# A change to a kernel

A Trainium2 kernel in Tile for eight cores. Each change is traced through the code before it is run; then its result is given, and at the end why.

## The inputs

From the reference program:

~~~python
kernel_name = 'mk_seq_preln_d1_jaxref_r8_60642f'
_drawn_inputs = setup_float32
def setup_float32(seed: int=0):
    np.random.seed(seed)
    _w = jnp.asarray
    def _L0_attn_setup():
        import jax, jax.numpy as jnp
        import numpy as np
        COSINE_SIM_SCALE = 8.0
        LN_EPS = 1e-05
        HEADS = 8
        def _l2norm(t, eps=1e-12):
            return t * jax.lax.rsqrt(jnp.sum(t * t, axis=-1, keepdims=True) + eps)
        key = jax.random.key(0)
        k1, k2, k3 = jax.random.split(key, 3)
        b, n, dim = (2, 256, 128)
        inner = 64
        return {'x': jax.random.normal(k1, (b, n, dim), dtype=jnp.float32), 'ln_w': jnp.ones((dim,), dtype=jnp.float32), 'ln_b': jnp.zeros((dim,), dtype=jnp.float32), 'w_qkv': jax.random.normal(k2, (dim, 3 * inner), dtype=jnp.float32) * 0.02, 'w_out': jax.random.normal(k3, (inner, dim), dtype=jnp.float32) * 0.02}
    _L0_attn_in = _L0_attn_setup()
    def _L0_ffn_setup():
        import jax, jax.numpy as jnp
        import numpy as np
        D, H, O, E, TOPK = (128, 512, 128, 8, 2)
        B, S = (4, 128)
        key = jax.random.key(0)
        ks = jax.random.split(key, 12)
        std = 0.02
        return {'hidden_states': jax.random.normal(ks[0], (B, S, D), dtype=jnp.float32), 'norm_weight': jnp.ones((D,), dtype=jnp.float32), 'router_w': jax.random.normal(ks[1], (E, D), dtype=jnp.float32) * std, 'sw1': jax.random.normal(ks[2], (D, H), dtype=jnp.float32) * (1.0 / np.sqrt(D)), 'sb1': jnp.zeros((H,), dtype=jnp.float32), 'sw2': jax.random.normal(ks[3], (H, O), dtype=jnp.float32) * (1.0 / np.sqrt(H)), 'sb2': jnp.zeros((O,), dtype=jnp.float32), 'ew1': jax.random.normal(ks[4], (E, D, H), dtype=jnp.float32) * (1.0 / np.sqrt(D)), 'eb1': jnp.zeros((E, H), dtype=jnp.float32), 'ew2': jax.random.normal(ks[5], (E, H, O), dtype=jnp.float32) * (1.0 / np.sqrt(H)), 'eb2': jnp.zeros((E, O), dtype=jnp.float32)}
    _L0_ffn_in = _L0_ffn_setup()
    _d = {'L0_attn_x': _L0_attn_in['x'], 'L0_attn_ln_w': _L0_attn_in['ln_w'], 'L0_attn_ln_b': _L0_attn_in['ln_b'], 'L0_attn_w_qkv': _L0_attn_in['w_qkv'], 'L0_attn_w_out': _L0_attn_in['w_out'], 'L0_ffn_norm_weight': _L0_ffn_in['norm_weight'], 'L0_ffn_router_w': _L0_ffn_in['router_w'], 'L0_ffn_sw1': _L0_ffn_in['sw1'], 'L0_ffn_sb1': _L0_ffn_in['sb1'], 'L0_ffn_sw2': _L0_ffn_in['sw2'], 'L0_ffn_sb2': _L0_ffn_in['sb2'], 'L0_ffn_ew1': _L0_ffn_in['ew1'], 'L0_ffn_eb1': _L0_ffn_in['eb1'], 'L0_ffn_ew2': _L0_ffn_in['ew2'], 'L0_ffn_eb2': _L0_ffn_in['eb2']}
    _x0 = _d['L0_attn_x']
    _d['L0_attn_x'] = jax.random.normal(jax.random.fold_in(jax.random.key(0), 1), (32, 256, 128), dtype=_x0.dtype)
    del _x0
    return _d
def setup_float32(seed=0):
    import zlib
    import numpy as np
    out = dict(_drawn_inputs(seed))
    spreads = {'L0_attn_ln_w': (1.0, 0.2),
     'L0_attn_ln_b': (0.0, 0.277),
     'L0_ffn_norm_weight': (1.0, 0.2),
     'L0_ffn_sb1': (0.0, 0.1),
     'L0_ffn_sb2': (0.0, 0.1),
     'L0_ffn_eb1': (0.0, 0.1),
     'L0_ffn_eb2': (0.0, 0.1)}
    factors = {}
    for name, (base, spread) in spreads.items():
        noise = np.random.default_rng([zlib.crc32(name.encode()), seed]).standard_normal(out[name].shape)
        drawn = base * np.exp(spread * noise) if base else spread * noise
        out[name] = jnp.asarray(drawn.astype(out[name].dtype))
    for name, factor in factors.items():
        out[name] = (out[name] * factor).astype(out[name].dtype)
    return out
def setup_inputs():
    return {k: jnp.asarray(v).astype(jnp.bfloat16) for k, v in setup_float32(0).items()}
~~~

## The kernel

This version passes the check below.

~~~python
from concourse import mybir
from concourse.masks import make_identity
ACT = mybir.ActivationFunctionType
ALU = mybir.AluOpType
AX = mybir.AxisListType
F32 = mybir.dt.float32
BF = mybir.dt.bfloat16
def input_shard_spec():
    return {"L0_attn_x": (("core_a", "core_b", "hbm"), None, None)}
def kernel(tc, ins, outs):
    nc = tc.nc
    out = outs[0]
    x_d = ins["L0_attn_x"]
    P, D, H, E, NB = 128, 128, 512, 8, 4
    NE = E + 1
    EPS = 1e-5
    import contextlib
    with contextlib.ExitStack() as st:
        cp = st.enter_context(tc.sbuf_pool(name="const", bufs=1))
        wk = st.enter_context(tc.sbuf_pool(name="work", bufs=4))
        hp = st.enter_context(tc.sbuf_pool(name="hid", bufs=4))
        dp = st.enter_context(tc.tile_pool(name="dram", bufs=2, space=mybir_dram()))
        ps_s = st.enter_context(tc.psum_pool(name="ps_s", bufs=2))
        ps_a = st.enter_context(tc.psum_pool(name="ps_a", bufs=2))
        ps_h = st.enter_context(tc.psum_pool(name="ps_h", bufs=2))
        ps_y = st.enter_context(tc.psum_pool(name="ps_y", bufs=2))
        nc.scalar.preload_act_table_set("natural_log_exp_and_others")
        x_sb = cp.tile([P, NB, 2, D], BF, name="x_sb")
        rows = cp.tile([3 + E, D], BF, name="rows")
        wqkv = cp.tile([D, 192], BF, name="wqkv")
        w1r = cp.tile([D, NE, H], BF, name="w1r")
        w2 = cp.tile([P, NE, 4, D], BF, name="w2")
        wout = cp.tile([P, D], BF, name="wout")
        b1 = cp.tile([1, NE, H], BF, name="b1")
        b2 = cp.tile([P, D], BF, name="b2")
        ident = cp.tile([P, P], BF, name="ident")
        make_identity(nc, ident[:])
        nc.sync.dma_start(out=x_sb[:, 0, :, :], in_=x_d[0, :, :].rearrange("(t p) d -> p t d", p=P))
        for i, n in enumerate(("L0_attn_ln_w", "L0_attn_ln_b", "L0_ffn_norm_weight")):
            nc.scalar.dma_start(out=rows[i:i + 1, :], in_=ins[n][:].unsqueeze(0))
        nc.scalar.dma_start(out=rows[3:, :], in_=ins["L0_ffn_router_w"][:, :])
        nc.scalar.preload_act_table_set("natural_log_exp_and_others")
        nc.sync.dma_start(out=wqkv[:], in_=ins["L0_attn_w_qkv"][:, :])
        nc.sync.dma_start(out=x_sb[:, 1:4, :, :].rearrange("p b t d -> p (b t) d"),
                          in_=x_d[1:4, :, :].rearrange("b (t p) d -> p (b t) d", p=P))
        nc.sync.dma_start(out=w1r[:, 0, :], in_=ins["L0_ffn_sw1"][:, :])
        nc.sync.dma_start(out=b1[:, 0, :], in_=ins["L0_ffn_sb1"][:].unsqueeze(0))
        nc.sync.dma_start(out=b1[:, 1:NE, :], in_=ins["L0_ffn_eb1"][:, :].unsqueeze(0))
        for e in range(0, E, 2):
            nc.sync.dma_start(out=w1r[:, 1 + e:3 + e, :], in_=ins["L0_ffn_ew1"][e:e + 2, :, :].rearrange("e d h -> d e h"))
        nc.gpsimd.memset(wout[:], 0.0)
        nc.gpsimd.memset(b2[:], 0.0)
        nc.sync.dma_start(out=wout[0:64, :], in_=ins["L0_attn_w_out"][:, :])
        nc.sync.dma_start(out=w2[:, 0, :, :], in_=ins["L0_ffn_sw2"][:, :].rearrange("(p c) o -> p c o", c=4))
        for e in range(0, E, 4):
            nc.sync.dma_start(out=w2[:, 1 + e:5 + e, :, :],
                              in_=ins["L0_ffn_ew2"][e:e + 4, :, :].rearrange("e (p c) o -> p e c o", c=4))
        epsc = cp.tile([P, 3], F32, name="epsc")
        nc.gpsimd.memset(epsc[:, 0:1], EPS * EPS)
        nc.gpsimd.memset(epsc[:, 1:2], 1e-12)
        nc.gpsimd.memset(epsc[:, 2:3], 1e-8 * EPS)
        onesd = cp.tile([1, P], BF, name="onesd")
        nc.gpsimd.memset(onesd[:], 1.0 / D)
        qkp, vaug, combp, onp = [], [], [], []
        for i in range(NB):
            qkp.append(cp.tile([P, 2, 2, 8, 32], BF, name=f"qkp{i}"))
            vaug.append(cp.tile([P, 2, 8, 9], BF, name=f"vaug{i}"))
            combp.append(cp.tile([P, 2, P], BF, name=f"combp{i}"))
            onp.append(cp.tile([P, 2, P], BF, name=f"onp{i}"))
        for i in range(NB):
            eng = nc.vector if i == 0 else nc.gpsimd
            eng.memset(qkp[i][:], 0.0)
            eng.memset(qkp[i][:, :, 0, :, 8:9], -1.0)
            eng.memset(qkp[i][:, :, 1, :, 8:9], 1.0)
            eng.memset(vaug[i][:, :, :, 8:9], 1.0)
        nc.sync.dma_start(out=b2[0:E, :], in_=ins["L0_ffn_eb2"][:, :])
        nc.sync.dma_start(out=b2[E:E + 1, :], in_=ins["L0_ffn_sb2"][:].unsqueeze(0))
        for i in range(NB):
            nc.gpsimd.memset(onp[i][:], 0.0)
            nc.gpsimd.memset(combp[i][:], 0.0)
            nc.gpsimd.memset(combp[i][:, :, E:E + 1], 1.0)
        rev = cp.tile([P, E], F32, name="rev")
        for e in range(E):
            nc.gpsimd.memset(rev[:, e:e + 1], float(E - e))
        cols_ps = ps_a.tile([P, 12], BF, name="cols_ps", tag="a")
        nc.tensor.transpose(cols_ps[:, 0:3 + E], rows[:], ident[0:3 + E, 0:3 + E])
        colf = cp.tile([P, 3 + E], F32, name="colf")
        nc.vector.tensor_copy(out=colf[:], in_=cols_ps[:, 0:3 + E])
        lnw, lnb, nw = colf[:, 0:1], colf[:, 1:2], colf[:, 2:3]
        cT = cp.tile([P, P], BF, name="cT")
        nc.vector.tensor_scalar(cT[:], ident[:], -1.0 / D, nw, ALU.add, ALU.mult)
        cTf = cp.tile([P, P], F32, name="cTf")
        nc.vector.tensor_scalar(cTf[:], ident[:], -1.0 / D, nw, ALU.add, ALU.mult)
        rhl = cp.tile([P, 2, E], BF, name="rhl")
        def router():
            rC_ps = ps_a.tile([P, E], F32, name="rC_ps", tag="a")
            nc.tensor.matmul(rC_ps[:], cTf[:], colf[:, 3:3 + E], start=True, stop=True)
            nc.vector.tensor_copy(out=rhl[:, 0, :], in_=rC_ps[:])
            nc.vector.tensor_tensor(rhl[:, 1, :], rC_ps[:], rhl[:, 0, :], ALU.subtract)
        router()
        w1 = cp.tile([D, NE, 4, P], BF, name="w1")
        def prep():
            for e in range(NE):
                ps = ps_h.tile([P, H], F32, name="w1ps", tag="h")
                nc.tensor.matmul(ps[:], cT[:], w1r[:, e, :], start=True, stop=False)
                nc.tensor.matmul(ps[:], onesd[:], b1[:, e, :], start=False, stop=True)
                nc.scalar.copy(w1[:, e, :, :], ps[:].rearrange("d (p c) -> d c p", c=4))
                yield 1.0
        every = cp.tile([P, NB, 8, 2 * D], BF, name="every")
        mine = cp.tile([P, NB, 2, D], BF, name="mine")
        revb = rev[:].unsqueeze(1).to_broadcast([P, 2, E])
        state = [dict() for _ in range(NB)]
        def attn(b):
            s = state[b]
            i = b
            st6 = wk.tile([P, 2, 6], F32, name="st6")
            mv = wk.tile([P, 2, 2], F32, name="mv")
            for t in range(2):
                nc.vector.bn_stats(st6[:, t, :], x_sb[:, b, t, :])
                nc.vector.bn_aggr(mv[:, t, :], st6[:, t, :])
            rs1 = wk.tile([P, 2], F32, name="rs1")
            nc.scalar.activation(rs1[:], mv[:, :, 1], ACT.Ln, bias=epsc[:, 0:1], scale=1.0 + EPS)
            nc.scalar.activation(rs1[:], rs1[:], ACT.Exp, scale=-0.5)
            xn = wk.tile([P, 2, D], BF, name="xn")
            for t in range(2):
                eng = nc.vector if b == 0 else nc.gpsimd
                eng.tensor_scalar(xn[:, t, :], x_sb[:, b, t, :], mv[:, t, 0:1], rs1[:, t:t + 1], ALU.subtract, ALU.mult)
            yield 1.6
            xT_ps = ps_a.tile([P, 2, P], BF, name="xT_ps", tag="a")
            for t in range(2):
                nc.tensor.transpose(xT_ps[:, t, :], xn[:, t, :], ident[:])
            xT = wk.tile([P, 2, P], BF, name="xT")
            nc.vector.tensor_scalar(xT[:], xT_ps[:], lnw, lnb, ALU.mult, ALU.add)
            yield 0.7
            qkv_ps = ps_a.tile([P, 2, 192], F32, name="qkv_ps", tag="a")
            for t in range(2):
                nc.tensor.matmul(qkv_ps[:, t, :], xT[:, t, :], wqkv[:], start=True, stop=True)
            sq = wk.tile([P, 2, P], F32, name="sq")
            nc.scalar.activation(sq[:], qkv_ps[:, :, 0:128], ACT.Square)
            nc.scalar.copy(vaug[i][:, :, :, 0:8], qkv_ps[:, :, 128:192].rearrange("p t (h d) -> p t h d", d=8))
            ss = wk.tile([P, 32], F32, name="ss")
            nc.vector.tensor_reduce(ss[:], sq[:].rearrange("p t (g d) -> p (t g) d", d=8), AX.X, ALU.add)
            nc.scalar.activation(ss[:], ss[:], ACT.Ln, bias=epsc[:, 1:2])
            nc.scalar.activation(ss[:], ss[:], ACT.Exp, scale=-0.5)
            for t in range(2):
                nc.vector.tensor_tensor(
                    qkp[i][:, t, :, :, 0:8].rearrange("p q h d -> p (q h) d"),
                    qkv_ps[:, t, 0:128].rearrange("p (g d) -> p g d", d=8),
                    ss[:, t * 16:(t + 1) * 16].unsqueeze(2).to_broadcast([P, 16, 8]), ALU.mult)
        def attn2(b):
            s = state[b]
            i = b
            qT_ps = ps_a.tile([P, 2, 2, 256], BF, name="qT_ps", tag="a")
            for t in range(2):
                for q in range(2):
                    for g in range(2):
                        nc.tensor.transpose(
                            qT_ps[:, q, g, t * 128:(t + 1) * 128],
                            qkp[i][:, t, q, g * 4:(g + 1) * 4, :].rearrange("p h d -> p (h d)"), ident[:])
            qT = wk.tile([P, 2, 2, 256], BF, name="qT")
            nc.vector.tensor_copy(out=qT[:, :, 0, :], in_=qT_ps[:, :, 0, :])
            nc.scalar.copy(qT[:, :, 1, :], qT_ps[:, :, 1, :])
            yield 1.3
            pT0 = wk.tile([P, 4, 2, 256], BF, name="pT0")
            pT1 = wk.tile([P, 4, 2, 128], BF, name="pT1")
            for r in range(4):
                s0 = ps_s.tile([P, 2, 256], F32, name="s0", tag="s")
                for g in range(2):
                    nc.tensor.matmul(s0[:, g, :], qT[32 * r:32 * r + 32, 1, g, 0:128], qT[32 * r:32 * r + 32, 0, g, :],
                                     start=True, stop=True, tile_position=(32 * r, 0))
                nc.scalar.activation(pT0[:, r, :, :], s0[:], ACT.Exp, scale=8.0)
                yield 0.5
            nc.gpsimd.affine_select(out=pT0[:, :, :, 0:128], in_=pT0[:, :, :, 0:128], pattern=[[0, 8], [1, 128]],
                                    compare_op=ALU.is_ge, fill=0.0, base=0, channel_multiplier=-1)
            for r in range(4):
                s1 = ps_s.tile([P, 2, 128], F32, name="s1", tag="s")
                for g in range(2):
                    nc.tensor.matmul(s1[:, g, :], qT[32 * r:32 * r + 32, 1, g, 128:256], qT[32 * r:32 * r + 32, 0, g, 128:256],
                                     start=True, stop=True, tile_position=(32 * r, 0))
                nc.scalar.activation(pT1[:, r, :, :], s1[:], ACT.Exp, scale=8.0)
                yield 0.3
            nc.gpsimd.affine_select(out=pT1[:], in_=pT1[:], pattern=[[0, 8], [1, 128]],
                                    compare_op=ALU.is_ge, fill=0.0, base=0, channel_multiplier=-1)
            yield 1.2
            o_ps = ps_a.tile([P, 2, 8, 9], F32, name="o_ps", tag="a")
            for r in range(4):
                for g in range(2):
                    h = g * 4 + r
                    nc.tensor.matmul(o_ps[:, 0, h, :], pT0[:, r, g, 0:128], vaug[i][:, 0, h, :], start=True, stop=True)
                    nc.tensor.matmul(o_ps[:, 1, h, :], pT0[:, r, g, 128:256], vaug[i][:, 0, h, :], start=True, stop=False)
                    nc.tensor.matmul(o_ps[:, 1, h, :], pT1[:, r, g, :], vaug[i][:, 1, h, :], start=False, stop=True)
            rec = wk.tile([P, 2, 8], F32, name="rec")
            nc.vector.reciprocal(rec[:], o_ps[:, :, :, 8])
            nc.vector.tensor_tensor(onp[i][:, :, 0:64].rearrange("p t (h d) -> p t h d", d=8), o_ps[:, :, :, 0:8],
                                    rec[:].unsqueeze(3).to_broadcast([P, 2, 8, 8]), ALU.mult)
            yield 1.3
            oT_ps = ps_a.tile([P, 2, P], BF, name="oT_ps", tag="a")
            for t in range(2):
                nc.tensor.transpose(oT_ps[:, t, :], onp[i][:, t, :], ident[:])
            oT = wk.tile([P, 2, P], BF, name="oT")
            nc.vector.tensor_copy(out=oT[:], in_=oT_ps[:])
            yield 0.7
            pr = ps_a.tile([P, 2, D], F32, name="pr", tag="a")
            for t in range(2):
                nc.tensor.matmul(pr[:, t, :], oT[:, t, :], wout[:], start=True, stop=True)
            x1 = cp.tile([P, 2, D], F32, name=f"x1_{b}")
            nc.vector.tensor_tensor(x1[:], pr[:], x_sb[:, b, :, :], ALU.add)
            s["x1"] = x1
            st6 = wk.tile([P, 2, 6], F32, name="st6b")
            mv = wk.tile([P, 2, 2], F32, name="mvb")
            for t in range(2):
                nc.vector.bn_stats(st6[:, t, :], x1[:, t, :])
                nc.vector.bn_aggr(mv[:, t, :], st6[:, t, :])
            rs2 = wk.tile([P, 2], F32, name="rs2")
            nc.scalar.activation(rs2[:], mv[:, :, 1], ACT.Ln, bias=epsc[:, 2:3], scale=1.0 + 1e-8)
            nc.scalar.activation(rs2[:], rs2[:], ACT.Exp, scale=-0.5)
            cc = wk.tile([P, 2], F32, name="cc")
            nc.vector.scalar_tensor_tensor(cc[:], mv[:, :, 0], -1.0, rs2[:], ALU.mult, ALU.mult)
            nc.vector.tensor_scalar(cc[:], cc[:], 1.0, None, ALU.add)
            vf = wk.tile([P, 2, D], F32, name="vf")
            vhl = wk.tile([P, 2, 2, D], BF, name="vhl")
            for t in range(2):
                nc.vector.tensor_scalar(vhl[:, 0, t, :], x1[:, t, :], rs2[:, t:t + 1], cc[:, t:t + 1], ALU.mult, ALU.add)
                nc.gpsimd.tensor_scalar(vf[:, t, :], x1[:, t, :], rs2[:, t:t + 1], cc[:, t:t + 1], ALU.mult, ALU.add)
            nc.gpsimd.tensor_tensor(vhl[:, 1, :, :], vf[:], vhl[:, 0, :, :], ALU.subtract)
            yield 2.5
            vT = wk.tile([P, 2, 256], BF, name="vT")
            for q in range(2):
                vT_ps = ps_a.tile([P, 2, P], BF, name="vT_ps", tag="a")
                for t in range(2):
                    nc.tensor.transpose(vT_ps[:, t, :], vhl[:, q, t, :], ident[:])
                nc.vector.tensor_copy(out=vT[:, q, :], in_=vT_ps[:].rearrange("p t f -> p (t f)"))
            s["vT"] = vT
            yield 0.7
            lg = ps_a.tile([P, 2, E], F32, name="lg", tag="a")
            for t in range(2):
                hi = vT[:, 0, t * 128:(t + 1) * 128]
                lo = vT[:, 1, t * 128:(t + 1) * 128]
                nc.tensor.matmul(lg[:, t, :], hi, rhl[:, 0, :], start=True, stop=False)
                nc.tensor.matmul(lg[:, t, :], hi, rhl[:, 1, :], start=False, stop=False)
                nc.tensor.matmul(lg[:, t, :], lo, rhl[:, 0, :], start=False, stop=True)
            p = wk.tile([P, 2, E], F32, name="p")
            nc.scalar.activation(p[:], lg[:], ACT.Exp, scale=-1.0)
            nc.vector.tensor_scalar(p[:], p[:], 1.0, None, ALU.add)
            nc.vector.reciprocal(p[:], p[:])
            def first_max(src, nm):
                m = wk.tile([P, 2], F32, name="m" + nm)
                nc.vector.tensor_reduce(m[:], src[:], AX.X, ALU.max)
                eq = wk.tile([P, 2, E], F32, name="eq" + nm)
                nc.vector.tensor_tensor(eq[:], src[:], m[:].unsqueeze(2).to_broadcast([P, 2, E]), ALU.is_equal)
                nc.vector.tensor_tensor(eq[:], eq[:], revb, ALU.mult)
                rm = wk.tile([P, 2], F32, name="rm" + nm)
                nc.vector.tensor_reduce(rm[:], eq[:], AX.X, ALU.max)
                f = wk.tile([P, 2, E], F32, name="f" + nm)
                nc.vector.tensor_tensor(f[:], eq[:], rm[:].unsqueeze(2).to_broadcast([P, 2, E]), ALU.is_equal)
                return m, f
            m1, f1 = first_max(p, "1")
            p2 = wk.tile([P, 2, E], F32, name="p2")
            nc.vector.scalar_tensor_tensor(p2[:], f1[:], -2.0, p[:], ALU.mult, ALU.add)
            m2, f2 = first_max(p2, "2")
            nc.vector.tensor_tensor(f1[:], f1[:], f2[:], ALU.add)
            nc.vector.tensor_tensor(f1[:], f1[:], p[:], ALU.mult)
            nc.vector.scalar_tensor_tensor(m1[:], m1[:], 1e-6, m2[:], ALU.add, ALU.add)
            nc.vector.reciprocal(m1[:], m1[:])
            comb = wk.tile([P, 2, E], F32, name="comb")
            nc.vector.tensor_tensor(comb[:], f1[:], m1[:].unsqueeze(2).to_broadcast([P, 2, E]), ALU.mult)
            nc.vector.tensor_copy(out=combp[i][:, :, 0:E], in_=comb[:])
            s["comb"] = comb
            yield 4.0
            cT_ps = ps_a.tile([P, 2, P], BF, name="cT_ps", tag="a")
            for t in range(2):
                nc.tensor.transpose(cT_ps[:, t, :], combp[i][:, t, :], ident[:])
            combT = wk.tile([P, 2, P], BF, name="combT")
            nc.vector.tensor_copy(out=combT[:], in_=cT_ps[:])
            s["combT"] = combT
            if b in LATE:
                return
            cd = dp.tile([E, 256], BF, name="cd")
            nc.sync.dma_start(out=cd[:, :], in_=combT[0:E, :, :].rearrange("e t p -> e (t p)"))
            cB = wk.tile([P, E, 256], BF, name="cB")
            nc.sync.dma_start(out=cB[:].rearrange("p e f -> p (e f)"), in_=cd[:, :].rearrange("e f -> (e f)").partition_broadcast(P))
            xe = wk.tile([P, E, 256], BF, name="xe")
            for e in range(0, E, 2):
                nc.gpsimd.tensor_tensor(xe[:, e:e + 2, :], cB[:, e:e + 2, :],
                                        vT[:, 0, :].unsqueeze(1).to_broadcast([P, 2, 256]), ALU.mult)
            s["xe"] = xe
        cnt = [0]
        def ffn(b):
            s = state[b]
            late = b in LATE
            acc = cp.tile([P, 2, D], F32, name=f"acc_{b}") if late else None
            steps = [(e, c2) for e in range(NE) for c2 in range(2)]
            hq = []
            yy = {}
            if not late:
                y = ps_y.tile([P, 2, D], F32, name="y")
                for e in range(NE):
                    yy[e] = y
            def layer1(e, c2):
                rhs = s["vT"][:, 0, :] if late or e == 0 else s["xe"][:, e - 1, :]
                hps = ps_h.tile([P, 2, 256], F32, name="hps", tag="h")
                for k in range(2):
                    nc.tensor.matmul(hps[:, k, :], w1[:, e, 2 * c2 + k, :], rhs, start=True, stop=True)
                h = hp.tile([P, 2, 256], BF, name="h")
                cnt[0] += 1
                if cnt[0] % 5 in (1, 3):
                    nc.vector.tensor_scalar(h[:], hps[:], 0.0, None, ALU.max)
                else:
                    nc.scalar.activation(h[:], hps[:], ACT.Relu)
                return h
            def layer2(e, c2, h):
                if late and c2 == 0:
                    yy[e] = ps_y.tile([P, 2, D], F32, name="y")
                y = yy[e]
                lastc = (late or e == NE - 1) and c2 == 1
                for k in range(2):
                    for t in range(2):
                        nc.tensor.matmul(y[:, t, :], h[:, k, t * 128:(t + 1) * 128], w2[:, e, 2 * c2 + k, :],
                                         start=(t == 0 and k == 0 and c2 == 0 and (late or e == 0)),
                                         stop=lastc and k == 1 and (late), skip_group_check=True)
                if late and c2 == 1:
                    if e == 0:
                        nc.vector.tensor_tensor(acc[:], y[:], s["x1"][:], ALU.add)
                    else:
                        for t in range(2):
                            nc.vector.scalar_tensor_tensor(acc[:, t, :], y[:, t, :], s["comb"][:, t, e - 1:e], acc[:, t, :],
                                                           ALU.mult, ALU.add)
            for n, (e, c2) in enumerate(steps):
                hq.append((e, c2, layer1(e, c2)))
                if len(hq) > 2:
                    layer2(*hq.pop(0))
                yield 0.5
            for q in hq:
                layer2(*q)
            if late:
                y = ps_y.tile([P, 2, D], F32, name="y")
            for t in range(2):
                nc.tensor.matmul(y[:, t, :], s["combT"][:, t, :], b2[:], start=(late and t == 0), stop=True, skip_group_check=True)
            nc.vector.tensor_tensor(mine[:, b, :, :], y[:], acc[:] if late else s["x1"][:], ALU.add)
            yield 0.5
        def merge(*gens):
            live = list(gens)
            while live:
                for g in list(live):
                    try:
                        next(g)
                    except StopIteration:
                        live.remove(g)
        LATE = (0,)
        merge(attn(0), attn(1))
        merge(attn(2), attn(3))
        merge(attn2(0), attn2(1), prep())
        merge(attn2(2), attn2(3))
        with tc.collective(replica_groups=[list(range(8))], shared_outs=[every[:]], sems=NB) as cc:
            for b in range(NB):
                merge(ffn(b))
                cc.remote_dma_broadcast_einops(every[:, b, :, :], mine[:, b, :, :].rearrange("p t d -> p (t d)"), remote_sem=cc.sems[b],
                                               repeat="R p f -> S p R f")
            for b in range(NB):
                cc.wait_inc(cc.sems[b], 16, acquire=[every[:, b, :, :]])
        for b in range(NB):
            for k in range(2):
                eng = nc.sync if k else nc.scalar
                eng.dma_start(out=out[:, :, :].rearrange("(r b) (t p) d -> b t p r d", b=NB, p=P)[b, k, :, :, :],
                              in_=every[:, b, :, :].rearrange("p r (t d) -> p t r d", d=D)[:, k, :, :])
def mybir_dram():
    import concourse.bass as bass
    return bass.MemoryType.DRAM
~~~

## The check

Each version is built for the chip and then run in the instruction-level simulator with its race detector on. The run must end, and the outputs must be finite and agree with the reference within bounds. A version can fail by a data race, a semaphore race, a deadlock, NaN or inf, wrong values, a read of memory that it has not written, or a refusal by the build. The simulator fills memory that was never written with NaN and refuses most reads of bytes that still belong to an earlier tile. Tile gives a tile its slot at its first write; tiles of one tag take their slots in the order in which the code first writes them, while other ready work may be reordered; a deadlock over slots is found when the kernel is built. The race detector takes semaphore waits and drains, with what follows from them, as order. Queue order serves between TensorE's matmuls and transposes, except in the row-tile case below; on another engine it does not order a compute instruction's write after an earlier compute instruction's read, whatever the distance. It also counts as data races, when nothing orders them, two engines on one PSUM bank and 32-partition quadrant, reads included; two matmuls from different row tiles of one tiling mode into one bank and quadrant; and two Pool instructions in which different Q7 cores both read or both write the same 16 partitions, the cores being counted from each operand's start partition. A wait on an engine's compute instruction covers its earlier compute instructions. Most reads of SBUF or PSUM bytes last written under another tensor's name are refused, padding included.

## Change 1, to the kernel above

~~~diff
--- before.py
+++ after.py
@@ -1,4 +1,5 @@
 from concourse import mybir
+import concourse.bass as bass
 from concourse.masks import make_identity
 ACT = mybir.ActivationFunctionType
 ALU = mybir.AluOpType
@@ -14,19 +15,20 @@
     P, D, H, E, NB = 128, 128, 512, 8, 4
     NE = E + 1
     EPS = 1e-5
+    LATE = (0,)
     import contextlib
     with contextlib.ExitStack() as st:
         cp = st.enter_context(tc.sbuf_pool(name="const", bufs=1))
         wk = st.enter_context(tc.sbuf_pool(name="work", bufs=4))
         hp = st.enter_context(tc.sbuf_pool(name="hid", bufs=4))
-        dp = st.enter_context(tc.tile_pool(name="dram", bufs=2, space=mybir_dram()))
+        dp = st.enter_context(tc.tile_pool(name="dram", bufs=4, space=bass.MemoryType.DRAM))
         ps_s = st.enter_context(tc.psum_pool(name="ps_s", bufs=2))
-        ps_a = st.enter_context(tc.psum_pool(name="ps_a", bufs=2))
+        ps_a = [st.enter_context(tc.psum_pool(name=f"ps_a{i}", bufs=1)) for i in range(2)]
         ps_h = st.enter_context(tc.psum_pool(name="ps_h", bufs=2))
         ps_y = st.enter_context(tc.psum_pool(name="ps_y", bufs=2))
-        nc.scalar.preload_act_table_set("natural_log_exp_and_others")
         x_sb = cp.tile([P, NB, 2, D], BF, name="x_sb")
-        rows = cp.tile([3 + E, D], BF, name="rows")
+        rowa = cp.tile([2, D], BF, name="rowa")
+        rowb = cp.tile([1 + E, D], BF, name="rowb")
         wqkv = cp.tile([D, 192], BF, name="wqkv")
         w1r = cp.tile([D, NE, H], BF, name="w1r")
         w2 = cp.tile([P, NE, 4, D], BF, name="w2")
@@ -36,16 +38,17 @@
         ident = cp.tile([P, P], BF, name="ident")
         make_identity(nc, ident[:])
         nc.sync.dma_start(out=x_sb[:, 0, :, :], in_=x_d[0, :, :].rearrange("(t p) d -> p t d", p=P))
-        for i, n in enumerate(("L0_attn_ln_w", "L0_attn_ln_b", "L0_ffn_norm_weight")):
-            nc.scalar.dma_start(out=rows[i:i + 1, :], in_=ins[n][:].unsqueeze(0))
-        nc.scalar.dma_start(out=rows[3:, :], in_=ins["L0_ffn_router_w"][:, :])
+        nc.scalar.dma_start(out=rowa[0:1, :], in_=ins["L0_attn_ln_w"][:].unsqueeze(0))
+        nc.scalar.dma_start(out=rowa[1:2, :], in_=ins["L0_attn_ln_b"][:].unsqueeze(0))
         nc.scalar.preload_act_table_set("natural_log_exp_and_others")
         nc.sync.dma_start(out=wqkv[:], in_=ins["L0_attn_w_qkv"][:, :])
         nc.sync.dma_start(out=x_sb[:, 1:4, :, :].rearrange("p b t d -> p (b t) d"),
                           in_=x_d[1:4, :, :].rearrange("b (t p) d -> p (b t) d", p=P))
+        nc.sync.dma_start(out=rowb[E:E + 1, :], in_=ins["L0_ffn_norm_weight"][:].unsqueeze(0))
         nc.sync.dma_start(out=w1r[:, 0, :], in_=ins["L0_ffn_sw1"][:, :])
         nc.sync.dma_start(out=b1[:, 0, :], in_=ins["L0_ffn_sb1"][:].unsqueeze(0))
         nc.sync.dma_start(out=b1[:, 1:NE, :], in_=ins["L0_ffn_eb1"][:, :].unsqueeze(0))
+        nc.sync.dma_start(out=rowb[0:E, :], in_=ins["L0_ffn_router_w"][:, :])
         for e in range(0, E, 2):
             nc.sync.dma_start(out=w1r[:, 1 + e:3 + e, :], in_=ins["L0_ffn_ew1"][e:e + 2, :, :].rearrange("e d h -> d e h"))
         nc.gpsimd.memset(wout[:], 0.0)
@@ -55,64 +58,69 @@
         for e in range(0, E, 4):
             nc.sync.dma_start(out=w2[:, 1 + e:5 + e, :, :],
                               in_=ins["L0_ffn_ew2"][e:e + 4, :, :].rearrange("e (p c) o -> p e c o", c=4))
+        nc.sync.dma_start(out=b2[0:E, :], in_=ins["L0_ffn_eb2"][:, :])
+        nc.sync.dma_start(out=b2[E:E + 1, :], in_=ins["L0_ffn_sb2"][:].unsqueeze(0))
         epsc = cp.tile([P, 3], F32, name="epsc")
         nc.gpsimd.memset(epsc[:, 0:1], EPS * EPS)
         nc.gpsimd.memset(epsc[:, 1:2], 1e-12)
         nc.gpsimd.memset(epsc[:, 2:3], 1e-8 * EPS)
         onesd = cp.tile([1, P], BF, name="onesd")
         nc.gpsimd.memset(onesd[:], 1.0 / D)
-        qkp, vaug, combp, onp = [], [], [], []
+        qkp, vaug, combp, onp, p16, m16 = [], [], [], [], [], []
         for i in range(NB):
             qkp.append(cp.tile([P, 2, 2, 8, 32], BF, name=f"qkp{i}"))
             vaug.append(cp.tile([P, 2, 8, 9], BF, name=f"vaug{i}"))
             combp.append(cp.tile([P, 2, P], BF, name=f"combp{i}"))
             onp.append(cp.tile([P, 2, P], BF, name=f"onp{i}"))
+            p16.append(cp.tile([P, 2, 16], F32, name=f"p16{i}"))
+            m16.append(cp.tile([P, 2, 8], F32, name=f"m16{i}"))
         for i in range(NB):
-            eng = nc.vector if i == 0 else nc.gpsimd
+            eng = nc.vector if i < 2 else nc.gpsimd
             eng.memset(qkp[i][:], 0.0)
             eng.memset(qkp[i][:, :, 0, :, 8:9], -1.0)
             eng.memset(qkp[i][:, :, 1, :, 8:9], 1.0)
             eng.memset(vaug[i][:, :, :, 8:9], 1.0)
-        nc.sync.dma_start(out=b2[0:E, :], in_=ins["L0_ffn_eb2"][:, :])
-        nc.sync.dma_start(out=b2[E:E + 1, :], in_=ins["L0_ffn_sb2"][:].unsqueeze(0))
         for i in range(NB):
             nc.gpsimd.memset(onp[i][:], 0.0)
+            nc.gpsimd.memset(p16[i][:], 0.0)
+            nc.gpsimd.memset(m16[i][:], 0.0)
             nc.gpsimd.memset(combp[i][:], 0.0)
             nc.gpsimd.memset(combp[i][:, :, E:E + 1], 1.0)
-        rev = cp.tile([P, E], F32, name="rev")
-        for e in range(E):
-            nc.gpsimd.memset(rev[:, e:e + 1], float(E - e))
-        cols_ps = ps_a.tile([P, 12], BF, name="cols_ps", tag="a")
-        nc.tensor.transpose(cols_ps[:, 0:3 + E], rows[:], ident[0:3 + E, 0:3 + E])
-        colf = cp.tile([P, 3 + E], F32, name="colf")
-        nc.vector.tensor_copy(out=colf[:], in_=cols_ps[:, 0:3 + E])
-        lnw, lnb, nw = colf[:, 0:1], colf[:, 1:2], colf[:, 2:3]
+        lncol = cp.tile([P, 2], F32, name="lncol")
+        nrcol = cp.tile([P, 1 + E], F32, name="nrcol")
         cT = cp.tile([P, P], BF, name="cT")
-        nc.vector.tensor_scalar(cT[:], ident[:], -1.0 / D, nw, ALU.add, ALU.mult)
         cTf = cp.tile([P, P], F32, name="cTf")
-        nc.vector.tensor_scalar(cTf[:], ident[:], -1.0 / D, nw, ALU.add, ALU.mult)
         rhl = cp.tile([P, 2, E], BF, name="rhl")
+        w1 = cp.tile([D, NE, 4, P], BF, name="w1")
+        def lnvec():
+            ps = ps_a[1].tile([P, 2], BF, name="lnps", tag="a")
+            nc.tensor.transpose(ps[:], rowa[:], ident[0:2, 0:2])
+            nc.vector.tensor_copy(out=lncol[:], in_=ps[:])
+        def centre():
+            ps = ps_h.tile([P, 10], BF, name="nrps", tag="h")
+            nc.tensor.transpose(ps[:, 0:1 + E], rowb[:], ident[0:1 + E, 0:1 + E])
+            nc.vector.tensor_copy(out=nrcol[:], in_=ps[:, 0:1 + E])
+            nc.vector.tensor_scalar(cT[:], ident[:], -1.0 / D, nrcol[:, E:E + 1], ALU.add, ALU.mult)
         def router():
-            rC_ps = ps_a.tile([P, E], F32, name="rC_ps", tag="a")
-            nc.tensor.matmul(rC_ps[:], cTf[:], colf[:, 3:3 + E], start=True, stop=True)
-            nc.vector.tensor_copy(out=rhl[:, 0, :], in_=rC_ps[:])
-            nc.vector.tensor_tensor(rhl[:, 1, :], rC_ps[:], rhl[:, 0, :], ALU.subtract)
-        router()
-        w1 = cp.tile([D, NE, 4, P], BF, name="w1")
-        def prep():
-            for e in range(NE):
-                ps = ps_h.tile([P, H], F32, name="w1ps", tag="h")
-                nc.tensor.matmul(ps[:], cT[:], w1r[:, e, :], start=True, stop=False)
-                nc.tensor.matmul(ps[:], onesd[:], b1[:, e, :], start=False, stop=True)
-                nc.scalar.copy(w1[:, e, :, :], ps[:].rearrange("d (p c) -> d c p", c=4))
-                yield 1.0
+            nc.vector.tensor_scalar(cTf[:], ident[:], -1.0 / D, nrcol[:, E:E + 1], ALU.add, ALU.mult)
+            ps = ps_h.tile([P, E], F32, name="rC_ps", tag="h")
+            nc.tensor.matmul(ps[:], cTf[:], nrcol[:, 0:E], start=True, stop=True)
+            nc.vector.tensor_copy(out=rhl[:, 0, :], in_=ps[:])
+            nc.vector.tensor_tensor(rhl[:, 1, :], ps[:], rhl[:, 0, :], ALU.subtract)
+        def prep(e, eng):
+            ps = ps_h.tile([P, H], F32, name="w1ps", tag="h")
+            nc.tensor.matmul(ps[:], cT[:], w1r[:, e, :], start=True, stop=False)
+            nc.tensor.matmul(ps[:], onesd[:], b1[:, e, :], start=False, stop=True)
+            src = ps[:].rearrange("d (p c) -> d c p", c=4)
+            if eng == "v":
+                nc.vector.tensor_copy(out=w1[:, e, :, :], in_=src)
+            else:
+                nc.scalar.copy(w1[:, e, :, :], src)
         every = cp.tile([P, NB, 8, 2 * D], BF, name="every")
         mine = cp.tile([P, NB, 2, D], BF, name="mine")
-        revb = rev[:].unsqueeze(1).to_broadcast([P, 2, E])
         state = [dict() for _ in range(NB)]
-        def attn(b):
-            s = state[b]
-            i = b
+        def attn1(b):
+            pa = ps_a[b % 2]
             st6 = wk.tile([P, 2, 6], F32, name="st6")
             mv = wk.tile([P, 2, 2], F32, name="mv")
             for t in range(2):
@@ -123,44 +131,40 @@
             nc.scalar.activation(rs1[:], rs1[:], ACT.Exp, scale=-0.5)
             xn = wk.tile([P, 2, D], BF, name="xn")
             for t in range(2):
-                eng = nc.vector if b == 0 else nc.gpsimd
-                eng.tensor_scalar(xn[:, t, :], x_sb[:, b, t, :], mv[:, t, 0:1], rs1[:, t:t + 1], ALU.subtract, ALU.mult)
-            yield 1.6
-            xT_ps = ps_a.tile([P, 2, P], BF, name="xT_ps", tag="a")
+                nc.vector.tensor_scalar(xn[:, t, :], x_sb[:, b, t, :], mv[:, t, 0:1], rs1[:, t:t + 1], ALU.subtract, ALU.mult)
+            xT_ps = pa.tile([P, 2, P], BF, name="xT_ps", tag="a")
             for t in range(2):
                 nc.tensor.transpose(xT_ps[:, t, :], xn[:, t, :], ident[:])
             xT = wk.tile([P, 2, P], BF, name="xT")
-            nc.vector.tensor_scalar(xT[:], xT_ps[:], lnw, lnb, ALU.mult, ALU.add)
-            yield 0.7
-            qkv_ps = ps_a.tile([P, 2, 192], F32, name="qkv_ps", tag="a")
+            nc.vector.tensor_scalar(xT[:], xT_ps[:], lncol[:, 0:1], lncol[:, 1:2], ALU.mult, ALU.add)
+            qkv_ps = pa.tile([P, 2, 192], F32, name="qkv_ps", tag="a")
             for t in range(2):
                 nc.tensor.matmul(qkv_ps[:, t, :], xT[:, t, :], wqkv[:], start=True, stop=True)
             sq = wk.tile([P, 2, P], F32, name="sq")
             nc.scalar.activation(sq[:], qkv_ps[:, :, 0:128], ACT.Square)
-            nc.scalar.copy(vaug[i][:, :, :, 0:8], qkv_ps[:, :, 128:192].rearrange("p t (h d) -> p t h d", d=8))
+            nc.scalar.copy(vaug[b][:, :, :, 0:8], qkv_ps[:, :, 128:192].rearrange("p t (h d) -> p t h d", d=8))
             ss = wk.tile([P, 32], F32, name="ss")
             nc.vector.tensor_reduce(ss[:], sq[:].rearrange("p t (g d) -> p (t g) d", d=8), AX.X, ALU.add)
-            nc.scalar.activation(ss[:], ss[:], ACT.Ln, bias=epsc[:, 1:2])
-            nc.scalar.activation(ss[:], ss[:], ACT.Exp, scale=-0.5)
+            rk = wk.tile([P, 32], F32, name="rk")
+            nc.scalar.activation(rk[:], ss[:], ACT.Ln, bias=epsc[:, 1:2])
+            nc.scalar.activation(rk[:], rk[:], ACT.Exp, scale=-0.5)
             for t in range(2):
                 nc.vector.tensor_tensor(
-                    qkp[i][:, t, :, :, 0:8].rearrange("p q h d -> p (q h) d"),
+                    qkp[b][:, t, :, :, 0:8].rearrange("p q h d -> p (q h) d"),
                     qkv_ps[:, t, 0:128].rearrange("p (g d) -> p g d", d=8),
-                    ss[:, t * 16:(t + 1) * 16].unsqueeze(2).to_broadcast([P, 16, 8]), ALU.mult)
+                    rk[:, t * 16:(t + 1) * 16].unsqueeze(2).to_broadcast([P, 16, 8]), ALU.mult)
         def attn2(b):
             s = state[b]
-            i = b
-            qT_ps = ps_a.tile([P, 2, 2, 256], BF, name="qT_ps", tag="a")
-            for t in range(2):
+            pa = ps_a[b % 2]
+            qT_ps = pa.tile([P, 2, 2, 256], BF, name="qT_ps", tag="a")
+            qT = wk.tile([P, 2, 2, 256], BF, name="qT")
+            for g in range(2):
                 for q in range(2):
-                    for g in range(2):
+                    for t in range(2):
                         nc.tensor.transpose(
                             qT_ps[:, q, g, t * 128:(t + 1) * 128],
-                            qkp[i][:, t, q, g * 4:(g + 1) * 4, :].rearrange("p h d -> p (h d)"), ident[:])
-            qT = wk.tile([P, 2, 2, 256], BF, name="qT")
-            nc.vector.tensor_copy(out=qT[:, :, 0, :], in_=qT_ps[:, :, 0, :])
-            nc.scalar.copy(qT[:, :, 1, :], qT_ps[:, :, 1, :])
-            yield 1.3
+                            qkp[b][:, t, q, g * 4:(g + 1) * 4, :].rearrange("p h d -> p (h d)"), ident[:])
+            nc.vector.tensor_copy(out=qT[:], in_=qT_ps[:])
             pT0 = wk.tile([P, 4, 2, 256], BF, name="pT0")
             pT1 = wk.tile([P, 4, 2, 128], BF, name="pT1")
             for r in range(4):
@@ -169,38 +173,36 @@
                     nc.tensor.matmul(s0[:, g, :], qT[32 * r:32 * r + 32, 1, g, 0:128], qT[32 * r:32 * r + 32, 0, g, :],
                                      start=True, stop=True, tile_position=(32 * r, 0))
                 nc.scalar.activation(pT0[:, r, :, :], s0[:], ACT.Exp, scale=8.0)
-                yield 0.5
-            nc.gpsimd.affine_select(out=pT0[:, :, :, 0:128], in_=pT0[:, :, :, 0:128], pattern=[[0, 8], [1, 128]],
-                                    compare_op=ALU.is_ge, fill=0.0, base=0, channel_multiplier=-1)
+                if r % 2:
+                    nc.gpsimd.affine_select(out=pT0[:, r - 1:r + 1, :, 0:128], in_=pT0[:, r - 1:r + 1, :, 0:128],
+                                            pattern=[[0, 4], [1, 128]],
+                                            compare_op=ALU.is_ge, fill=0.0, base=0, channel_multiplier=-1)
             for r in range(4):
                 s1 = ps_s.tile([P, 2, 128], F32, name="s1", tag="s")
                 for g in range(2):
                     nc.tensor.matmul(s1[:, g, :], qT[32 * r:32 * r + 32, 1, g, 128:256], qT[32 * r:32 * r + 32, 0, g, 128:256],
                                      start=True, stop=True, tile_position=(32 * r, 0))
                 nc.scalar.activation(pT1[:, r, :, :], s1[:], ACT.Exp, scale=8.0)
-                yield 0.3
-            nc.gpsimd.affine_select(out=pT1[:], in_=pT1[:], pattern=[[0, 8], [1, 128]],
-                                    compare_op=ALU.is_ge, fill=0.0, base=0, channel_multiplier=-1)
-            yield 1.2
-            o_ps = ps_a.tile([P, 2, 8, 9], F32, name="o_ps", tag="a")
+                if r % 2:
+                    nc.gpsimd.affine_select(out=pT1[:, r - 1:r + 1, :, :], in_=pT1[:, r - 1:r + 1, :, :], pattern=[[0, 4], [1, 128]],
+                                            compare_op=ALU.is_ge, fill=0.0, base=0, channel_multiplier=-1)
+            o_ps = pa.tile([P, 2, 8, 9], F32, name="o_ps", tag="a")
             for r in range(4):
                 for g in range(2):
                     h = g * 4 + r
-                    nc.tensor.matmul(o_ps[:, 0, h, :], pT0[:, r, g, 0:128], vaug[i][:, 0, h, :], start=True, stop=True)
-                    nc.tensor.matmul(o_ps[:, 1, h, :], pT0[:, r, g, 128:256], vaug[i][:, 0, h, :], start=True, stop=False)
-                    nc.tensor.matmul(o_ps[:, 1, h, :], pT1[:, r, g, :], vaug[i][:, 1, h, :], start=False, stop=True)
+                    nc.tensor.matmul(o_ps[:, 0, h, :], pT0[:, r, g, 0:128], vaug[b][:, 0, h, :], start=True, stop=True)
+                    nc.tensor.matmul(o_ps[:, 1, h, :], pT0[:, r, g, 128:256], vaug[b][:, 0, h, :], start=True, stop=False)
+                    nc.tensor.matmul(o_ps[:, 1, h, :], pT1[:, r, g, :], vaug[b][:, 1, h, :], start=False, stop=True)
             rec = wk.tile([P, 2, 8], F32, name="rec")
             nc.vector.reciprocal(rec[:], o_ps[:, :, :, 8])
-            nc.vector.tensor_tensor(onp[i][:, :, 0:64].rearrange("p t (h d) -> p t h d", d=8), o_ps[:, :, :, 0:8],
+            nc.vector.tensor_tensor(onp[b][:, :, 0:64].rearrange("p t (h d) -> p t h d", d=8), o_ps[:, :, :, 0:8],
                                     rec[:].unsqueeze(3).to_broadcast([P, 2, 8, 8]), ALU.mult)
-            yield 1.3
-            oT_ps = ps_a.tile([P, 2, P], BF, name="oT_ps", tag="a")
-            for t in range(2):
-                nc.tensor.transpose(oT_ps[:, t, :], onp[i][:, t, :], ident[:])
+            oT_ps = pa.tile([P, 2, P], BF, name="oT_ps", tag="a")
+            for t in range(2):
+                nc.tensor.transpose(oT_ps[:, t, :], onp[b][:, t, :], ident[:])
             oT = wk.tile([P, 2, P], BF, name="oT")
             nc.vector.tensor_copy(out=oT[:], in_=oT_ps[:])
-            yield 0.7
-            pr = ps_a.tile([P, 2, D], F32, name="pr", tag="a")
+            pr = pa.tile([P, 2, D], F32, name="pr", tag="a")
             for t in range(2):
                 nc.tensor.matmul(pr[:, t, :], oT[:, t, :], wout[:], start=True, stop=True)
             x1 = cp.tile([P, 2, D], F32, name=f"x1_{b}")
@@ -211,65 +213,59 @@
             for t in range(2):
                 nc.vector.bn_stats(st6[:, t, :], x1[:, t, :])
                 nc.vector.bn_aggr(mv[:, t, :], st6[:, t, :])
+            ln2 = wk.tile([P, 2], F32, name="ln2")
+            nc.scalar.activation(ln2[:], mv[:, :, 1], ACT.Ln, bias=epsc[:, 2:3], scale=1.0 + 1e-8)
+            sd = wk.tile([P, 2], F32, name="sd")
+            nc.scalar.activation(sd[:], ln2[:], ACT.Exp, scale=0.5)
             rs2 = wk.tile([P, 2], F32, name="rs2")
-            nc.scalar.activation(rs2[:], mv[:, :, 1], ACT.Ln, bias=epsc[:, 2:3], scale=1.0 + 1e-8)
-            nc.scalar.activation(rs2[:], rs2[:], ACT.Exp, scale=-0.5)
-            cc = wk.tile([P, 2], F32, name="cc")
-            nc.vector.scalar_tensor_tensor(cc[:], mv[:, :, 0], -1.0, rs2[:], ALU.mult, ALU.mult)
-            nc.vector.tensor_scalar(cc[:], cc[:], 1.0, None, ALU.add)
+            nc.scalar.activation(rs2[:], ln2[:], ACT.Exp, scale=-0.5)
+            nc.vector.tensor_tensor(sd[:], mv[:, :, 0], sd[:], ALU.subtract)
             vf = wk.tile([P, 2, D], F32, name="vf")
             vhl = wk.tile([P, 2, 2, D], BF, name="vhl")
             for t in range(2):
-                nc.vector.tensor_scalar(vhl[:, 0, t, :], x1[:, t, :], rs2[:, t:t + 1], cc[:, t:t + 1], ALU.mult, ALU.add)
-                nc.gpsimd.tensor_scalar(vf[:, t, :], x1[:, t, :], rs2[:, t:t + 1], cc[:, t:t + 1], ALU.mult, ALU.add)
+                nc.vector.tensor_scalar(vhl[:, 0, t, :], x1[:, t, :], sd[:, t:t + 1], rs2[:, t:t + 1], ALU.subtract, ALU.mult)
+                nc.gpsimd.tensor_scalar(vf[:, t, :], x1[:, t, :], sd[:, t:t + 1], rs2[:, t:t + 1], ALU.subtract, ALU.mult)
             nc.gpsimd.tensor_tensor(vhl[:, 1, :, :], vf[:], vhl[:, 0, :, :], ALU.subtract)
-            yield 2.5
             vT = wk.tile([P, 2, 256], BF, name="vT")
+            vT_ps = pa.tile([P, 2, 2, P], BF, name="vT_ps", tag="a")
             for q in range(2):
-                vT_ps = ps_a.tile([P, 2, P], BF, name="vT_ps", tag="a")
                 for t in range(2):
-                    nc.tensor.transpose(vT_ps[:, t, :], vhl[:, q, t, :], ident[:])
-                nc.vector.tensor_copy(out=vT[:, q, :], in_=vT_ps[:].rearrange("p t f -> p (t f)"))
+                    nc.tensor.transpose(vT_ps[:, q, t, :], vhl[:, q, t, :], ident[:])
+                nc.vector.tensor_copy(out=vT[:, q, :], in_=vT_ps[:, q, :, :].rearrange("p t f -> p (t f)"))
             s["vT"] = vT
-            yield 0.7
-            lg = ps_a.tile([P, 2, E], F32, name="lg", tag="a")
+            lg = pa.tile([P, 2, E], F32, name="lg", tag="a")
             for t in range(2):
                 hi = vT[:, 0, t * 128:(t + 1) * 128]
                 lo = vT[:, 1, t * 128:(t + 1) * 128]
                 nc.tensor.matmul(lg[:, t, :], hi, rhl[:, 0, :], start=True, stop=False)
                 nc.tensor.matmul(lg[:, t, :], hi, rhl[:, 1, :], start=False, stop=False)
                 nc.tensor.matmul(lg[:, t, :], lo, rhl[:, 0, :], start=False, stop=True)
-            p = wk.tile([P, 2, E], F32, name="p")
-            nc.scalar.activation(p[:], lg[:], ACT.Exp, scale=-1.0)
-            nc.vector.tensor_scalar(p[:], p[:], 1.0, None, ALU.add)
-            nc.vector.reciprocal(p[:], p[:])
-            def first_max(src, nm):
-                m = wk.tile([P, 2], F32, name="m" + nm)
-                nc.vector.tensor_reduce(m[:], src[:], AX.X, ALU.max)
-                eq = wk.tile([P, 2, E], F32, name="eq" + nm)
-                nc.vector.tensor_tensor(eq[:], src[:], m[:].unsqueeze(2).to_broadcast([P, 2, E]), ALU.is_equal)
-                nc.vector.tensor_tensor(eq[:], eq[:], revb, ALU.mult)
-                rm = wk.tile([P, 2], F32, name="rm" + nm)
-                nc.vector.tensor_reduce(rm[:], eq[:], AX.X, ALU.max)
-                f = wk.tile([P, 2, E], F32, name="f" + nm)
-                nc.vector.tensor_tensor(f[:], eq[:], rm[:].unsqueeze(2).to_broadcast([P, 2, E]), ALU.is_equal)
-                return m, f
-            m1, f1 = first_max(p, "1")
-            p2 = wk.tile([P, 2, E], F32, name="p2")
-            nc.vector.scalar_tensor_tensor(p2[:], f1[:], -2.0, p[:], ALU.mult, ALU.add)
-            m2, f2 = first_max(p2, "2")
-            nc.vector.tensor_tensor(f1[:], f1[:], f2[:], ALU.add)
-            nc.vector.tensor_tensor(f1[:], f1[:], p[:], ALU.mult)
-            nc.vector.scalar_tensor_tensor(m1[:], m1[:], 1e-6, m2[:], ALU.add, ALU.add)
-            nc.vector.reciprocal(m1[:], m1[:])
+            ex = wk.tile([P, 2, E], F32, name="ex")
+            nc.scalar.activation(ex[:], lg[:], ACT.Exp, scale=-1.0)
+            nc.vector.tensor_scalar(ex[:], ex[:], 1.0, None, ALU.add)
+            p = p16[b]
+            nc.vector.reciprocal(p[:, :, 0:E], ex[:])
+            top = wk.tile([P, 2, 8], F32, name="top")
+            for t in range(2):
+                nc.vector.max(top[:, t, :], p[:, t, 0:E])
+            m2 = m16[b]
+            nc.vector.tensor_copy(out=m2[:, :, 0:2], in_=top[:, :, 0:2])
+            rest = wk.tile([P, 2, 16], F32, name="rest")
+            for t in range(2):
+                nc.vector.match_replace(rest[:, t, :], m2[:, t, :], p[:, t, :], 0.0)
+            den = wk.tile([P, 2], F32, name="den")
+            nc.vector.scalar_tensor_tensor(den[:], top[:, :, 0], 1e-6, top[:, :, 1], ALU.add, ALU.add)
+            nc.vector.reciprocal(den[:], den[:])
+            sel = wk.tile([P, 2, E], F32, name="sel")
+            nc.vector.tensor_tensor(sel[:], p[:, :, 0:E], rest[:, :, 0:E], ALU.subtract)
             comb = wk.tile([P, 2, E], F32, name="comb")
-            nc.vector.tensor_tensor(comb[:], f1[:], m1[:].unsqueeze(2).to_broadcast([P, 2, E]), ALU.mult)
-            nc.vector.tensor_copy(out=combp[i][:, :, 0:E], in_=comb[:])
+            nc.vector.tensor_tensor(combp[b][:, :, 0:E], sel[:], den[:].unsqueeze(2).to_broadcast([P, 2, E]), ALU.mult)
+            if b in LATE:
+                nc.vector.tensor_tensor(comb[:], sel[:], den[:].unsqueeze(2).to_broadcast([P, 2, E]), ALU.mult)
             s["comb"] = comb
-            yield 4.0
-            cT_ps = ps_a.tile([P, 2, P], BF, name="cT_ps", tag="a")
-            for t in range(2):
-                nc.tensor.transpose(cT_ps[:, t, :], combp[i][:, t, :], ident[:])
+            cT_ps = pa.tile([P, 2, P], BF, name="cT_ps", tag="a")
+            for t in range(2):
+                nc.tensor.transpose(cT_ps[:, t, :], combp[b][:, t, :], ident[:])
             combT = wk.tile([P, 2, P], BF, name="combT")
             nc.vector.tensor_copy(out=combT[:], in_=cT_ps[:])
             s["combT"] = combT
@@ -303,7 +299,7 @@
                     nc.tensor.matmul(hps[:, k, :], w1[:, e, 2 * c2 + k, :], rhs, start=True, stop=True)
                 h = hp.tile([P, 2, 256], BF, name="h")
                 cnt[0] += 1
-                if cnt[0] % 5 in (1, 3):
+                if cnt[0] % 2:
                     nc.vector.tensor_scalar(h[:], hps[:], 0.0, None, ALU.max)
                 else:
                     nc.scalar.activation(h[:], hps[:], ACT.Relu)
@@ -329,7 +325,6 @@
                 hq.append((e, c2, layer1(e, c2)))
                 if len(hq) > 2:
                     layer2(*hq.pop(0))
-                yield 0.5
             for q in hq:
                 layer2(*q)
             if late:
@@ -337,25 +332,24 @@
             for t in range(2):
                 nc.tensor.matmul(y[:, t, :], s["combT"][:, t, :], b2[:], start=(late and t == 0), stop=True, skip_group_check=True)
             nc.vector.tensor_tensor(mine[:, b, :, :], y[:], acc[:] if late else s["x1"][:], ALU.add)
-            yield 0.5
-        def merge(*gens):
-            live = list(gens)
-            while live:
-                for g in list(live):
-                    try:
-                        next(g)
-                    except StopIteration:
-                        live.remove(g)
-        LATE = (0,)
-        merge(attn(0), attn(1))
-        merge(attn(2), attn(3))
-        merge(attn2(0), attn2(1), prep())
-        merge(attn2(2), attn2(3))
+        lnvec()
+        attn1(0)
+        attn1(1)
+        attn1(2)
+        attn1(3)
+        centre()
+        router()
+        attn2(0)
+        attn2(1)
+        for e in range(NE):
+            prep(e, "vs"[e % 2])
+        attn2(2)
+        attn2(3)
         with tc.collective(replica_groups=[list(range(8))], shared_outs=[every[:]], sems=NB) as cc:
             for b in range(NB):
-                merge(ffn(b))
-                cc.remote_dma_broadcast_einops(every[:, b, :, :], mine[:, b, :, :].rearrange("p t d -> p (t d)"), remote_sem=cc.sems[b],
-                                               repeat="R p f -> S p R f")
+                ffn(b)
+                cc.remote_dma_broadcast_einops(every[:, b, :, :], mine[:, b, :, :].rearrange("p t d -> p (t d)"),
+                                               remote_sem=cc.sems[b], repeat="R p f -> S p R f")
             for b in range(NB):
                 cc.wait_inc(cc.sems[b], 16, acquire=[every[:, b, :, :]])
         for b in range(NB):
@@ -363,6 +357,3 @@
                 eng = nc.sync if k else nc.scalar
                 eng.dma_start(out=out[:, :, :].rearrange("(r b) (t p) d -> b t p r d", b=NB, p=P)[b, k, :, :, :],
                               in_=every[:, b, :, :].rearrange("p r (t d) -> p t r d", d=D)[:, k, :, :])
-def mybir_dram():
-    import concourse.bass as bass
-    return bass.MemoryType.DRAM
~~~

### Trace

1. The diff, in order.
- `LATE` moves to the top. The `dram` pool goes to 4 bufs. `ps_a` becomes two pools with bufs=1 each. One table preload and `mybir_dram` go.
- `rows` splits into `rowa` [2,128] and `rowb` [9,128], with norm weight in row 8 and router in rows 0:8. The `b2` DMAs move earlier.
- `p16` [P,2,16] and `m16` [P,2,8] are added. `qkp`/`vaug` of block 1 are set by vector. `rev` goes.
- `lnvec`, `centre`, `router` and `prep(e, eng)` build `lncol`, `nrcol`, `cT`, `cTf`, `rhl` and `w1`. Tag `h` is used by three of them.
- `attn1`: `xn` always on vector, `rk` separate from `ss`.
- `attn2`: one `qT` copy, `affine_select` per pair of r, normalisation through `sd`, one `vT_ps`, top-2 by `max` and `match_replace`, `comb` written only for block 0.
- `ffn`: relu alternates engines. All yields and `merge` go, and calls are sequential.

2. PSUM space. `ps_s` 2, `ps_a` 1+1, `ps_h` 2 and `ps_y` 2 give 8 banks. The largest tiles are `qT_ps`, 2·2·256·2 = 2048 bytes, and `w1ps`, 512·4 = 2048 bytes, one bank each.

3. Can a one-slot `ps_a` pool lock? Pool 1 sees `lnps`, then `xT_ps`, `qkv_ps` of block 1, the same for block 3, then attn2(1), attn2(3). Pool 0 sees blocks 0, 2, then attn2(0), attn2(2). `xT_ps` is last read by the `xT` tensor_scalar, on which `qkv_ps` depends. `qkv_ps` is last read by the `qkp` multiply, which waits for `rk`. In attn2 the chain is `qT_ps`→`qT`, `o_ps`→`onp`, `oT_ps`→`oT`, `pr`→`x1`, `vT_ps`→`vT`, `lg`→`ex`, `cT_ps`→`combT`. Each tile's last reader needs no later tile of its tag, so every release is reachable.

4. Tag `h`: `nrps`, `rC_ps`, nine `w1ps`, then 72 `hps`. `rC_ps` needs `cTf`, made from `nrcol`, the copy that frees `nrps`. `w1ps` needs `cT` and `onesd`, both complete independently. For e=0,4,8 the copy is on vector; e=1 is on scalar. Each frees its bank. w1[e] is covered for e=0..8 before `layer1` reads it.

5. Are the row columns right? The transpose of `rowb` puts router in columns 0:8 and norm in column 8. `nrcol[:, E:E+1]` is column 8, and the router matmul takes `nrcol[:, 0:E]`. `lncol` 0 is ln_w, 1 is ln_b. The Trainium skill's PSUM page says a 2-byte transpose writes pairs, an odd last element paired with zero: 9 elements reach column 9 of a 10-wide tile, inside it, and the copy reads 0:9. The two-element `lnps` is one aligned word. Both loads precede their transposes in the code.

6. `b2` DMAs: is the memset still first? `nc.gpsimd.memset(b2[:], 0.0)` stands above the `w2` loads, ahead of the new place, so rows 0:9 hold the biases and 9:128 zero.

7. Masks. After r=1 the slice `pT0[:, 0:2, :, 0:128]` has r stride 512 and g stride 256, so 4 runs of 128; after r=3, the same for 2:4. Pattern `[[0,4],[1,128]]` counts 512 elements and restarts j in each run. pT1's pair is 4·128 contiguous. Condition j − partition ≥ 0 is unchanged. All four r are covered. The exps of r=2 write bytes disjoint from the select of 0:2. All Pool operands start at partition 0, so the cores line up.

8. Score banks. `s0` r=0 and r=2 share a slot but have different row tiles. The r=2 matmul waits for release by the r=0 exp, which itself waited for the r=0 matmuls. Both g in one tile use one row tile. No pair remains unordered.

9. `vT_ps` holds q=0 and q=1 in one bank. Can the q=1 transposes meet the vector copy of q=0? They are two engines on one tensor's bank. Tile tracks dependencies per bank, so the copy waits for the first two transposes, the next two wait for the copy, and the second copy waits for them. These transposes overwrite and clear only bits, so q=0 data is not damaged either.

10. Normalisation. `ln2` = ln(var(1+1e-8)+1e-13), `sd` = exp(0.5·ln2), `rs2` = exp(−0.5·ln2). Then `sd` becomes mean − sd. The output is (x1 − mean + sd)·rs2 = (x1 − mean)·rs2 + 1, up to exp error. The former version gave x1·rs2 + 1 − mean·rs2, the same. The Trainium skill's ScalarE page measures exp at most 165 ULP off, about 2e-5. The constant must sum to D for the `onesd` bias term, so bias shifts by about 2e-5 relative: harmless. In the router the constant is cancelled by the centring matrix. Scalar and vector instructions on `sd` are joined by data dependencies. The Pool op takes SBUF operands only, with two fp32 pointer scalars of one dtype.

11. Top-2. Sigmoids lie in (0,1), so are positive. `max` over exactly 8 elements gives `top` sorted. `m2` = {v1, v2, six zeros}, its tail from `memset(m16[i])`. `p` has 8 values and 8 zeros from `memset(p16[i])`. The replacement of v1 and v2 gives 0.0. Do the six zeros in the match list hurt? They can match only zeros in columns 8:16, or an already replaced entry, and write 0.0 again. With v1 = v2 two occurrences are taken, the first ones, as the old index rule did. `sel` = p − rest is v1, v2 at their places, 0 elsewhere. `den` = v1+1e-6+v2. The fp32 copy and max are exact, so matching by equality holds. The operand order is output, values to match, data, constant; shapes 16, 8, 16 fit it.

12. `comb` is created for blocks 1 to 3 but never written. Does anything read it? `s["comb"][:, t, e - 1:e]` sits under `if late`, block 0 only, which writes it. A slot is given only at a first write, so the others take none.

13. Do leftover generators exist? attn1, attn2, prep and ffn lose every `yield`, so direct calls execute. `return` for block 0 leaves after `combT`. Block 0 needs no `xe`, since `late` selects `vT`.

14. Work slots: every tag has at most four tiles over four blocks with bufs=4; `st6b`, `mvb` stay distinct. `hid` holds h for at most three queued steps against 4. `cd` has three tiles in the DRAM pool.

15. Accumulation in `y`: block 1 starts once at e=0, c2=0, k=0, t=0; t=1 finds clear bits and overwrites. A middle step e=4 adds, and the final b2 matmuls add. `o_ps` never has another start between its two-part group. Relu on vector for odd counts and scalar for even reads one `hps` tile each, released by that reader.

16. The collective keeps its four sends, sems[b] to 16 and acquires of `every[:, b]`. `ffn(b)` writes `mine[:, b]` before each send as before. SBUF growth is p16/m16 at 4·(128+64) = 768 bytes plus small tiles.

17. Nothing found stands as a fault. The riskiest new access is `match_replace` reading padded columns; the gpsimd memsets of `p16` and `m16` close it by supplying zeros. Remaining doubt lies in builder acceptance of the never-written `comb` and of the new vector calls. The forecast is a pass.

Verdict before the run: it passes the check (chance of passing: 87 in 100).

### Result

The version passed the check.

## Why change 1 passed

A near version read memory that it had not written, or went out of bounds:

~~~text
concourse.bass_interp.WorkerFailure: Worker process crashed during simulation: 1 (exit code 1), 2 (exit code 1), 3 (exit code 1), 4 (exit code 1), 5 (exit code 1), 6 (exit code 1), 7 (exit code 1), 8 (exit code 1)
Worker 1 raised RuntimeError: Attempt to read data for sbuf tensor rhl_227 (id: 46) accessed memory that's uninitialized
(The other workers' errors are in this exception's `raised`, and on stderr.)
~~~

From that version to this one:

~~~diff
--- before.py
+++ after.py
@@ -338,11 +338,10 @@
         attn1(2)
         attn1(3)
+        centre()
+        router()
         attn2(0)
         attn2(1)
-        centre()
         for e in range(NE):
             prep(e, "vs"[e % 2])
-            if e == 0:
-                router()
         attn2(2)
         attn2(3)
~~~

What decides it is where the calls stand. `router()` is the only writer of `rhl`, and each `attn2(b)` reads it in the logits matmuls, as in `nc.tensor.matmul(lg[:, t, :], hi, rhl[:, 0, :], start=True, stop=False)`. With the generators gone, the Python call order is the order in which the accesses are recorded. Tile orders a read only after a write traced before it. A later write gives the read nothing to wait for and is instead held behind it.

The passing version calls `centre()`, `router()`, then `attn2(0)`. `centre()` writes `nrcol` and `cT`. `router()` writes `cTf` from `nrcol`, then both halves of `rhl`, so the first logits matmul depends on finished data. `cT` is also there before `prep`.

The near version calls `attn2(0)` and `attn2(1)` first, and `router()` only inside the `prep` loop at `e == 0`. Its run stops with "Attempt to read data for sbuf tensor rhl_227 (id: 46) accessed memory that's uninitialized". The message names the tensor. The reader is likely the first `lg` matmul of `attn2(0)` or `attn2(1)`, which it does not name. The earlier kernel was protected by its plain `router()` call ahead of `merge(attn2(0), attn2(1), prep())`. Tile tracks dependencies by the accesses already recorded for each tile, and the message agrees with that rule.

The trace in hindsight. The forecast was right, but the steps do not close the place where the near version broke. Step 4 follows `nrps`, `cTf` and `rC_ps` for bank release and checks that `w1` is written before `layer1`. Step 3 lists `lg` only as a bank user. No step sets the write of `rhl` in `router()` against its read in `attn2(0)`, and step 17 names the padded `match_replace` columns as the riskiest access instead. Step 2's list of the largest PSUM tiles leaves out `s0` and `hps`, which are also 2048 bytes; each still fits one bank. The pass settles step 17's open doubt: the build takes the never-written `comb` of blocks 1 to 3 and the new vector calls. It also agrees with the release chains of steps 3 and 4 and the zero padding of step 11. It settles nothing about the chip.

To carry over. When a rewrite moves one-time setup into helper functions and replaces interleaved generators by plain calls, list for each constant tile the call that writes it and the first call that reads it, and check that the writing call is traced first.
